# A change to a kernel

A Trainium2 kernel in Tile for eight cores. Each change is traced through the code before it is run; then its result is given, and at the end why.

## The inputs

From the reference program:

~~~python
kernel_name = 'mk_rec_standalone_d1_rec_r8_6adf0b'
_drawn_inputs = setup_float32
def setup_float32(seed: int=0):
    np.random.seed(seed)
    _w = jnp.asarray
    def _rec_inputs():
        import jax
        import jax.numpy as jnp
        _rk = jax.random.key(0)
        r_x = -0.000611745 + 1.00059 * jax.random.normal(jax.random.fold_in(_rk, 1), (512, 39, 64), jnp.float32)
        return r_x
    r_x = _rec_inputs()
    def _L0_rec_setup():
        import jax, jax.numpy as jnp
        import numpy as np
        B, M, D = (1024, 39, 64)
        H1, H2 = (128, 128)
        def _cin_forward(x, Ws):
            x0 = x
            h = x
            outs = []
            for W in Ws:
                h = jnp.einsum('bid,bjd,ijh->bhd', x0, h, W)
                outs.append(h)
            out = jnp.concatenate(outs, axis=1)
            return out.sum(axis=-1)
        key = jax.random.key(0)
        kx, k0, k1 = jax.random.split(key, 3)
        x = jax.random.normal(kx, (B, M, D), dtype=jnp.float32)
        W0 = jax.random.uniform(k0, (M, M, H1), minval=-0.05, maxval=0.05, dtype=jnp.float32)
        W1 = jax.random.uniform(k1, (M, H1, H2), minval=-0.05, maxval=0.05, dtype=jnp.float32)
        return {'x': x, 'W0': W0, 'W1': W1}
    _L0_rec_all = _L0_rec_setup()
    _L0_rec_in = {k: v for k, v in _L0_rec_all.items() if k in ('W0', 'W1')}
    del _L0_rec_all
    return {'r_x': r_x, 'L0_rec_W0': _L0_rec_in['W0'], 'L0_rec_W1': _L0_rec_in['W1']}
def setup_float32(seed=0):
    import zlib
    import numpy as np
    out = dict(_drawn_inputs(seed))
    spreads = {}
    factors = {}
    for name, (base, spread) in spreads.items():
        noise = np.random.default_rng([zlib.crc32(name.encode()), seed]).standard_normal(out[name].shape)
        drawn = base * np.exp(spread * noise) if base else spread * noise
        out[name] = jnp.asarray(drawn.astype(out[name].dtype))
    for name, factor in factors.items():
        out[name] = (out[name] * factor).astype(out[name].dtype)
    return out
def setup_inputs():
    return {k: jnp.asarray(v).astype(jnp.bfloat16) for k, v in setup_float32(0).items()}
~~~

## The kernel

This version passes the check below.

~~~python
import concourse.bass as bass
import concourse.tile as tile
from concourse import mybir
BF = mybir.dt.bfloat16
F32 = mybir.dt.float32
NB, M, D, H = 64, 39, 64, 128
XW = 60
NQ = 800
GT = 4
NG = 8
NS = 20
def input_shard_spec():
    return {"r_x": (("core_a", "core_b", "hbm"), None, None)}
def mkap(base, off, dims):
    return bass.AP(base.tensor, base.offset + off, [list(base.ap[0])] + [list(d) for d in dims])
ORDER = """
d:512 d:512 d:512 d:448 xm0:pe xe0:act d:512 d:320 xm1:pe p0.0:dve xe1:act p0.1:dve p0.2:dve p1.0:dve d:512 d:512 d:512 d:128
T0.0:pe p1.1:dve wa0:pe p0.3:dve te0.0:act p1.2:dve d:256 d:256 wa2:pe p0.4:dve we0:act wa1:pe p1.3:dve we2:act T0.1:pe p1.4:dve
xm2:pe we1:dve te0.1:act T0.2:pe xe2:dve d:256 d:256 wt0:pe te0.2:act p2.0:dve wt1:pe wv0:act T1.0:pe p2.1:dve wv1:act T1.1:pe
T1.2:pe te1.0:act p2.2:dve d:256 xm3:pe G0.0:pe te1.2:act p2.3:dve te1.1:act p2.4:dve T2.0:pe xe3:act ge0:dve te2.0:act T2.1:pe
p4.0:dve G1.0:pe te2.1:act p4.1:dve T2.2:pe p4.2:dve ge1:act T3.0:pe te2.2:act T3.1:pe xm4:pe te3.0:act p4.3:dve T3.2:pe G2.0:pe
xe4:dve te3.1:act p4.4:dve te3.2:act T4.0:pe ge2:dve T5.0:pe te4.0:act p6.0:dve T4.1:pe G3.0:pe te5.0:dve te4.1:act T4.2:pe
ge3:dve T5.1:pe te4.2:act p6.1:dve T5.2:pe te5.1:act W0:pe p6.2:dve te5.2:act G4.0:pe Wv0:act p6.3:dve p6.4:dve S0:pe ge4:act
T6.0:pe so0:act T7.0:pe te6.0.1:act te6.0.0:dve T6.1:pe G5.0:pe te7.0.1:act te7.0.0:dve te6.1.0:act te6.1.1:act T7.1:pe ge5:dve
T6.2:pe T7.2:pe te7.1.1:dve te7.1.0:act G6.0:pe te6.2:act te7.2:dve G7.0:pe G6.1:pe G7.1:pe G6.2:pe G7.2:pe ge6:dve ge7:act W1:pe
Wv1:act S1:pe so1:act
"""
def emit_all(tc, tasks, dummy):
    with tc.manual_schedule(engines={mybir.EngineType.PE, mybir.EngineType.DVE, mybir.EngineType.Activation}):
        for tok in ORDER.split():
            name, eng = tok.split(":")
            if name == "d":
                dummy(int(eng))
            else:
                tasks[name].emit(eng)
def kernel(tc, ins, outs):
    nc = tc.nc
    x, w0, w1 = ins["r_x"], ins["L0_rec_W0"], ins["L0_rec_W1"]
    out = outs[0]
    ALU = mybir.AluOpType
    COPY = mybir.ActivationFunctionType.Copy
    with (
        tc.sbuf_pool(name="const", bufs=1) as cp,
        tc.sbuf_pool(name="pp", bufs=3) as pp,
        tc.sbuf_pool(name="tp", bufs=4) as tp,
        tc.psum_pool(name="pst", bufs=3) as pst,
        tc.psum_pool(name="psg", bufs=1) as psg,
        tc.psum_pool(name="pss", bufs=1) as pss,
    ):
        xi = cp.tile([M, NB, D], BF, name="xi")
        wab = cp.tile([2 * M, M, H], BF, name="wab")
        w1s = cp.tile([H, M, H], BF, name="w1s")
        def xdma(eng, lo, hi):
            eng.dma_start(out=xi[:, lo:hi, :], in_=x[lo:hi, :, :].rearrange("b i d -> i b d"))
        xdma(nc.sync, 0, 8)
        xdma(nc.scalar, 8, 16)
        nc.sync.dma_start(out=wab[0:M, :, :], in_=w0[:, :, :])
        nc.sync.dma_start(out=wab[M:2 * M, 0:16, :], in_=w0[0:16, :, :].rearrange("a b h -> b a h"))
        nc.sync.dma_start(out=wab[M:2 * M, 16:39, :], in_=w0[16:39, :, :].rearrange("a b h -> b a h"))
        xdma(nc.sync, 16, 32)
        xdma(nc.sync, 32, 64)
        nc.sync.dma_start(out=w1s[:, :, :], in_=w1[:, :, :].rearrange("i j h -> j i h"))
        sel = cp.tile([2 * M, 58], BF, name="sel")
        nc.gpsimd.memset(sel[:], 0.0)
        for k in range(3):
            nc.gpsimd.affine_select(out=sel[:], in_=sel[:], pattern=[[1, 58]], compare_op=ALU.not_equal, fill=1.0, base=M * k - 19, channel_multiplier=-1)
        ident = cp.tile([128, 128], BF, name="ident")
        nc.gpsimd.memset(ident[:], 1.0)
        nc.gpsimd.affine_select(out=ident[:], in_=ident[:], pattern=[[1, 128]], compare_op=ALU.is_equal, fill=0.0, base=0, channel_multiplier=-1)
        stk = cp.tile([128, 32], BF, name="stk")
        nc.gpsimd.tensor_copy(stk[0:32, :], ident[0:32, 0:32])
        for k in range(1, 4):
            nc.gpsimd.tensor_copy(stk[32 * k:32 * k + 32, :], ident[32 * k:32 * k + 32, 32 * k:32 * k + 32])
        dm = cp.tile([128, 512], BF, name="dm")
        nc.vector.memset(dm[:].bitcast(mybir.dt.uint32), 0)
        xl = cp.tile([128, 32, XW], BF, name="xl")
        nc.vector.memset(xl[:, :, 58:60], 1.0)
        wq = cp.tile([128, NQ], BF, name="wq")
        nc.gpsimd.memset(wq[:, 640:800], 0.0)
        CS = [0, 128, 256, 384, 512, 640, 672]
        ws = cp.tile([128, 7, H], BF, name="ws")
        nc.gpsimd.memset(ws[:, 6, :], 0.0)
        gsb = cp.tile([128, 40, NB], BF, name="gsb")
        def evac(eng, dst, src):
            if eng == "act":
                nc.scalar.activation(dst, src, COPY)
            else:
                nc.vector.tensor_copy(dst, src)
        def evc(n):
            return {"act": (61 + n) / 1200.0 + 0.02, "dve": (62 + n) / 960.0 + 0.02}
        tasks = []
        class Task:
            def __init__(self, name, engs, prio, deps, emit, at=0.0, takes=None, frees=()):
                self.name, self.engs, self.prio, self.deps, self.emit = name, engs, prio, [d for d in deps if d], emit
                self.at, self.takes, self.frees, self.end, self.eng = at, takes, frees, None, None
                tasks.append(self)
        st = {}
        SEM = 0.12
        xev = {}
        for k, (t0, n, at) in enumerate(((0, 4, 11.05), (4, 4, 11.5), (8, 8, 15.3), (16, 8, 16.2), (24, 8, 16.2))):
            def mm(eng, t0=t0, n=n, k=k):
                ps = pss.tile([128, 8, 64], F32, name="ps_s")
                st["x", k] = ps
                for j in range(n):
                    t = t0 + j
                    nc.tensor.matmul(ps[:, j, 0:58], lhsT=xi[:, 2 * t:2 * t + 2, :].rearrange("p b d -> p (b d)"), rhs=sel[0:M, :], start=True, stop=True)
            def ev(eng, t0=t0, n=n, k=k):
                evac(eng, xl[:, t0:t0 + n, 0:58], st["x", k][:, 0:n, 0:58])
            g = t0 // 4
            m = Task(f"xm{k}", {"pe": 0.05 * n}, g - 3.0, [], mm, at=at, takes="pss")
            e = Task(f"xe{k}", evc(58 * n), g - 3.0, [m], ev, frees=("pss",))
            for t in range(t0, t0 + n):
                xev[t // 4] = e
        wadd = []
        wjobs = (((0, 1), "pst"), ((2, 3), "pst"), ((4,), "pss"))
        wm_b = []
        for k, (cs, pool) in enumerate(wjobs):
            def mb(eng, k=k, cs=cs, pool=pool):
                ps = st["w", k] = pst.tile([128, 2, 512], F32, name="ps_t") if pool == "pst" else pss.tile([128, 1, 512], F32, name="ps_s")
                for j, c in enumerate(cs):
                    for il in range(8 if c < 4 else 7):
                        nc.tensor.matmul(ps[:, j, 64 * il:64 * il + 58], lhsT=wab[:, 8 * c + il, :], rhs=sel[:, :], start=True, stop=True)
            def ev(eng, k=k, cs=cs):
                ps, n, c0 = st["w", k], len(cs), cs[0]
                ni = 8 if c0 < 4 else 7
                o = 19 + 8 * c0
                evac(eng, mkap(wq[:], c0 * 160 + 8, [[160, n], [8, NS - 1], [1, ni]]), mkap(ps[:, 0, :], o - 1, [[520, n], [-1, NS - 1], [65, ni]]))
                d0, s0 = mkap(wq[:], c0 * 160, [[160, n], [1, ni]]), mkap(ps[:, 0, :], o, [[520, n], [65, ni]])
                if eng == "act":
                    nc.scalar.activation(d0, s0, COPY, scale=0.5)
                else:
                    nc.vector.tensor_scalar_mul(d0, s0, 0.5)
            n = len(cs)
            m2 = Task(f"wa{k}", {"pe": 0.25 * n}, -3, [], mb, at=13.65 if k == 0 else 14.9, takes=pool)
            c1, c2 = evc(152 * n), evc(8 * n)
            wadd.append(Task(f"we{k}", {e: c1[e] + c2[e] for e in c1}, -3, [m2], ev, frees=(pool,)))
        wt, wsv = [], []
        for k, (a, b) in enumerate(((0, 4), (4, 7))):
            def wtm(eng, k=k, a=a, b=b):
                ps = st["wt", k] = pst.tile([128, 2, 512], F32, name="ps_t")[:, 0, 0:256].bitcast(BF).rearrange("p (c h) -> p c h", c=4) if k == 0 else pss.tile([128, 4, 128], BF, name="ps_s")
                for c in range(a, b):
                    nc.tensor.transpose(ps[:, c - a, :], wq[:, CS[c]:CS[c] + 128], ident[:, :])
            def wse(eng, k=k, a=a, b=b):
                ps = st["wt", k]
                if k == 0:
                    evac(eng, ws[:, 0:4, :], ps[:, 0:4, :])
                else:
                    evac(eng, ws[:, 4:6, :], ps[:, 0:2, :])
                    evac(eng, ws[96:128, 6, :], ps[96:128, 2, :])
            pool = "pst" if k == 0 else "pss"
            m = Task(f"wt{k}", {"pe": 0.1 * (b - a)}, -3, wadd, wtm, takes=pool)
            wsv.append(Task(f"wv{k}", evc(512), -3, [m], wse, frees=(pool,)))
        BATCH = {0: 1, 1: 1, 2: 2, 4: 2, 6: 2}
        pt = {}
        npend = {}
        for g0, n in BATCH.items():
            for k in range(5):
                def pr(eng, g0=g0, n=n, k=k):
                    if k == 0:
                        st["P", g0] = pp.tile([128, 8, NQ], BF, name="P")
                    xb = 19 + g0 * GT * XW + 8 * k
                    nc.vector.tensor_tensor(mkap(st["P", g0][:], 160 * k, [[NQ, n * GT], [8, NS], [1, 8]]),
                                            mkap(xl[:], xb, [[XW, n * GT], [0, NS], [1, 8]]),
                                            mkap(xl[:], xb, [[XW, n * GT], [-1, NS], [1, 8]]), ALU.mult)
                prev = pt.get((g0, k - 1))
                pt[g0, k] = Task(f"p{g0}.{k}", {"dve": (66 + n * GT * 80) / 960.0}, g0 - 2.5, [xev[g0], xev[g0 + n - 1], prev], pr,
                                 takes="pp" if k == 0 else None)
        gev = {}
        for g in range(NG):
            g0 = max(k for k in BATCH if k <= g)
            te = []
            tms = []
            for part, (a, b) in enumerate(((0, 3), (3, 6), (6, 7))):
                pool = "pst"
                def tm(eng, g=g, g0=g0, a=a, b=b, part=part):
                    if part == 0:
                        st["T", g] = tp.tile([128, 7, 2, GT, 40], BF, name="T")
                    P = st["P", g0]
                    ps = pst.tile([128, 2, 512], F32, name="ps_t")
                    st["t", g, part] = ps
                    for t in range(GT):
                        for c in range(a, b):
                            for h in range(2):
                                o = (c - a) * 160 + t * 40
                                nc.tensor.matmul(ps[:, h, o:o + 40], lhsT=P[64 * h:64 * h + 64, (g - g0) * GT + t, CS[c]:CS[c] + 128],
                                                 rhs=xl[64 * h:64 * h + 64, g * GT + t, 19:59], start=True, stop=True)
                def tv(eng, g=g, a=a, b=b, part=part):
                    n = b - a
                    evac(eng, st["T", g][:, a:b, :, :, :].rearrange("p c h t i -> p h c (t i)"),
                         st["t", g, part][:, :, 0:160 * n].rearrange("p h (c f) -> p h c f", c=n))
                m = Task(f"T{g}.{part}", {"pe": 0.30 if part < 2 else 0.1}, g + part * 0.01, [pt[g0, 2 if part == 0 else 4], tms[-1] if tms else None], tm, at=13.65,
                         takes=pool, frees=(("pp",) if part == 2 and (g == NG - 1 or g + 1 in BATCH) else ()))
                tms.append(m)
                if g >= 6 and part < 2:
                    def tvh(eng, h, g=g, a=a, b=b, part=part):
                        n = b - a
                        evac(eng, st["T", g][:, a:b, h, :, :].rearrange("p c t i -> p c (t i)"),
                             st["t", g, part][:, h, 0:160 * n].rearrange("p (c f) -> p c f", c=n))
                    te.append([Task(f"te{g}.{part}.{h}", evc(160 * (b - a)), g + part * 0.01, [m], lambda eng, h=h, f=tvh: f(eng, h), frees=((pool, 0.5),)) for h in range(2)])
                else:
                    te.append([Task(f"te{g}.{part}", evc(320 * (b - a)), g + part * 0.01, [m], tv, frees=((pool, 1),))])
            def gm(eng, g=g, part=0):
                T = st["T", g]
                if part == 0:
                    st["G", g] = (psg.tile([128, 512], F32, name="ps_g") if g % 2 == 0 else pss.tile([128, 512], F32, name="ps_s"))[:, 0:320].rearrange("p (h t i) -> p h t i", h=2, t=GT)
                ps = st["G", g]
                for c in ((0, 1, 2), (3, 4, 5), (6,))[part]:
                    nc.tensor.matmul(ps[:, :, :, :].rearrange("p h t i -> p (h t i)"), lhsT=ws[:, c, :],
                                     rhs=T[:, c, :, :, :].rearrange("p h t i -> p (h t i)"), start=c == 0, stop=c == 6)
            def gv(eng, g=g):
                evac(eng, mkap(gsb[:], 8 * g, [[1, 2], [2, GT], [NB, 40]]), st["G", g][:, :, :, :])
            m = None
            gb = "psg" if g % 2 == 0 else "pss"
            if g < 6:
                m = Task(f"G{g}.0", {"pe": 1.155}, g + 1.2, te[0] + te[1] + te[2] + wsv, lambda eng, f=gm: [f(eng, part=p) for p in range(3)], takes=gb)
            else:
                for part in range(3):
                    m = Task(f"G{g}.{part}", {"pe": 0.165 if part == 2 else 0.495}, g + 1.2, te[part] + wsv + [m], lambda eng, p=part, f=gm: f(eng, part=p), takes=gb if part == 0 else None)
            gev[g] = Task(f"ge{g}", evc(320), g, [m], gv, frees=((gb, 1),))
        mine = [cp.tile([32, 256], BF, name=f"mine{k}") for k in range(2)]
        for hf in range(2):
            def om(eng, hf=hf):
                ps = st["o", hf] = pst.tile([128, 2, 512], F32, name="ps_t")
                for i in range(M):
                    q = i % 4
                    nc.tensor.matmul(ps[32 * q:32 * q + 32, 0, 0:128], lhsT=gsb[:, i, 32 * hf:32 * hf + 32], rhs=w1s[:, i, :],
                                     start=i < 4, stop=i >= M - 4, tile_position=(0, 32 * q))
            def ov(eng, hf=hf):
                st["op", hf] = cp.tile([128, 128], BF, name=f"op{hf}")
                evac(eng, st["op", hf][:, :], st["o", hf][:, 0, 0:128])
            def os(eng, hf=hf):
                ps = st["o", hf]
                nc.tensor.matmul(ps[0:32, 1, 0:128], lhsT=gsb[:, 39, 32 * hf:32 * hf + 32], rhs=ident[:, :], start=True, stop=True, tile_position=(0, 0))
                nc.tensor.matmul(ps[0:32, 1, 128:256], lhsT=stk[:, :], rhs=st["op", hf][:, :], start=True, stop=True, tile_position=(0, 0))
            def oe(eng, hf=hf):
                evac(eng, mine[hf][:, :], st["o", hf][0:32, 1, 0:256])
            pr = 6.5 if hf == 0 else -5
            m = Task(f"W{hf}", {"pe": 0.75}, pr, [gev[g] for g in range(4 * hf, 4 * hf + 4)], om, at=23.5, takes="pst")
            v = Task(f"Wv{hf}", evc(128), pr, [m], ov)
            m2 = Task(f"S{hf}", {"pe": 0.2}, pr, [v], os)
            Task(f"so{hf}", evc(256), pr, [m2], oe, frees=("pst",))
        def dummy(n):
            nc.tensor.matmul(scr[:, 0:n], lhsT=dm[:, 0:128], rhs=dm[:, 0:n], start=True, stop=True)
        scr = psg.tile([128, 512], F32, name="ps_g")
        emit_all(tc, {t.name: t for t in tasks}, dummy)
        every = cp.tile([32, 2, 8, 256], BF, name="every")
        for hf in range(2):
            with tc.collective(replica_groups=[list(range(8))], shared_outs=[every[:, hf, :, :]], sems=1) as cc:
                (recv,) = cc.sems
                cc.remote_dma_broadcast_einops(every[:, hf, :, :], mine[hf][:], remote_sem=recv, repeat="R p f -> S p R f")
                cc.wait_inc(recv, 16, acquire=[every[:, hf, :, :]])
            nc.sync.dma_start(out=out[:, :].rearrange("(r h p) f -> h p r f", r=8, h=2)[hf], in_=every[:, hf, :, :])
~~~

## The check

Each version is built for the chip and then run in the instruction-level simulator with its race detector on. The run must end, and the outputs must be finite and agree with the reference within bounds. A version can fail by a data race, a semaphore race, a deadlock, NaN or inf, wrong values, a read of memory that it has not written, or a refusal by the build. The simulator fills memory that was never written with NaN and refuses most reads of bytes that still belong to an earlier tile. Tile gives a tile its slot at its first write; tiles of one tag take their slots in the order in which the code first writes them, while other ready work may be reordered; a deadlock over slots is found when the kernel is built.

## Change 1, to the kernel above

~~~diff
--- before.py
+++ after.py
@@ -14,16 +14,16 @@
 def mkap(base, off, dims):
     return bass.AP(base.tensor, base.offset + off, [list(base.ap[0])] + [list(d) for d in dims])
 ORDER = """
-d:512 d:512 d:512 d:448 xm0:pe xe0:act d:512 d:320 xm1:pe p0.0:dve xe1:act p0.1:dve p0.2:dve p1.0:dve d:512 d:512 d:512 d:128
-T0.0:pe p1.1:dve wa0:pe p0.3:dve te0.0:act p1.2:dve d:256 d:256 wa2:pe p0.4:dve we0:act wa1:pe p1.3:dve we2:act T0.1:pe p1.4:dve
-xm2:pe we1:dve te0.1:act T0.2:pe xe2:dve d:256 d:256 wt0:pe te0.2:act p2.0:dve wt1:pe wv0:act T1.0:pe p2.1:dve wv1:act T1.1:pe
-T1.2:pe te1.0:act p2.2:dve d:256 xm3:pe G0.0:pe te1.2:act p2.3:dve te1.1:act p2.4:dve T2.0:pe xe3:act ge0:dve te2.0:act T2.1:pe
-p4.0:dve G1.0:pe te2.1:act p4.1:dve T2.2:pe p4.2:dve ge1:act T3.0:pe te2.2:act T3.1:pe xm4:pe te3.0:act p4.3:dve T3.2:pe G2.0:pe
-xe4:dve te3.1:act p4.4:dve te3.2:act T4.0:pe ge2:dve T5.0:pe te4.0:act p6.0:dve T4.1:pe G3.0:pe te5.0:dve te4.1:act T4.2:pe
-ge3:dve T5.1:pe te4.2:act p6.1:dve T5.2:pe te5.1:act W0:pe p6.2:dve te5.2:act G4.0:pe Wv0:act p6.3:dve p6.4:dve S0:pe ge4:act
-T6.0:pe so0:act T7.0:pe te6.0.1:act te6.0.0:dve T6.1:pe G5.0:pe te7.0.1:act te7.0.0:dve te6.1.0:act te6.1.1:act T7.1:pe ge5:dve
-T6.2:pe T7.2:pe te7.1.1:dve te7.1.0:act G6.0:pe te6.2:act te7.2:dve G7.0:pe G6.1:pe G7.1:pe G6.2:pe G7.2:pe ge6:dve ge7:act W1:pe
-Wv1:act S1:pe so1:act
+d:512 d:512 d:512 d:448 xm0:pe xe0:dve p0.0:dve d:512 d:384 xm1:pe p0.1:dve xe1:act p0.2:dve p0.3:dve p1.0:dve d:512 d:512 d:512
+d:96 T0.0:pe wa0:pe p0.4:dve te0.0:act p1.1:dve d:192 T0.1:pe p1.2:dve we0:act wa2:pe p1.3:dve wa1:pe te0.1:act we2:dve T1.0:pe
+p1.4:dve xm2:pe we1:act te1.0:dve T1.1:pe xe2:act wt0:pe te1.1:act wt1:pe p2.0:dve T1.2:pe p2.1:dve wv1:act p2.2:dve wv0:act d:256
+d:256 d:256 d:256 d:256 d:160 T0.2:pe p2.3:dve xm3:pe te0.2:act p3.0:dve d:160 T2.0:pe xe3:act p2.4:dve G0.0:pe te1.2:act p3.1:dve
+te2.0:act p3.2:dve p3.3:dve T2.1:pe ge0:act p4.0:dve T3.0:pe te2.1:act T2.2:pe G1.0:pe p3.4:dve p4.1:dve te2.2:act te3.0:act
+T3.1:pe p4.2:dve G2.0:pe ge1:act p4.3:dve te3.1:act p4.4:dve T3.2:pe ge2:act xm4:pe te3.2:dve T4.0:pe xe4:act T4.1:pe te4.0:dve
+T4.2:pe G3.0:pe te4.1:act p6.0:dve te4.2:act T5.0:pe p6.1:dve ge3:act T5.1:pe te5.0:act G4.0:pe p6.2:dve te5.1:act p6.3:dve
+T5.2:pe T6.0:pe ge4:act te5.2:dve W0:pe te6.0.0:act p6.4:dve te6.0.1:act T7.0:pe Wv0:dve T6.1:pe te7.0.1:dve S0:pe te6.1.1:act
+G5.0:pe te6.1.0:dve so0:act te7.0.0:act T7.1:pe ge5:act T6.2:pe T7.2:pe G6.0:pe te7.1.1:act te6.2:dve te7.2:act G7.0:pe
+te7.1.0:act G6.1:pe G7.1:pe G6.2:pe G7.2:pe ge6:dve ge7:act W1:pe Wv1:act S1:pe so1:act
 """
 def emit_all(tc, tasks, dummy):
     with tc.manual_schedule(engines={mybir.EngineType.PE, mybir.EngineType.DVE, mybir.EngineType.Activation}):
@@ -67,10 +67,11 @@
         ident = cp.tile([128, 128], BF, name="ident")
         nc.gpsimd.memset(ident[:], 1.0)
         nc.gpsimd.affine_select(out=ident[:], in_=ident[:], pattern=[[1, 128]], compare_op=ALU.is_equal, fill=0.0, base=0, channel_multiplier=-1)
-        stk = cp.tile([128, 32], BF, name="stk")
-        nc.gpsimd.tensor_copy(stk[0:32, :], ident[0:32, 0:32])
+        stk = cp.tile([128, 128], BF, name="stk")
+        nc.gpsimd.memset(stk[:, 32:128], 0.0)
+        nc.gpsimd.tensor_copy(stk[0:32, 0:32], ident[0:32, 0:32])
         for k in range(1, 4):
-            nc.gpsimd.tensor_copy(stk[32 * k:32 * k + 32, :], ident[32 * k:32 * k + 32, 32 * k:32 * k + 32])
+            nc.gpsimd.tensor_copy(stk[32 * k:32 * k + 32, 0:32], ident[32 * k:32 * k + 32, 32 * k:32 * k + 32])
         dm = cp.tile([128, 512], BF, name="dm")
         nc.vector.memset(dm[:].bitcast(mybir.dt.uint32), 0)
         xl = cp.tile([128, 32, XW], BF, name="xl")
@@ -119,7 +120,8 @@
                 ps = st["w", k] = pst.tile([128, 2, 512], F32, name="ps_t") if pool == "pst" else pss.tile([128, 1, 512], F32, name="ps_s")
                 for j, c in enumerate(cs):
                     for il in range(8 if c < 4 else 7):
-                        nc.tensor.matmul(ps[:, j, 64 * il:64 * il + 58], lhsT=wab[:, 8 * c + il, :], rhs=sel[:, :], start=True, stop=True)
+                        i = 8 * c + il
+                        nc.tensor.matmul(ps[:, j, 64 * il + i:64 * il + i + 20], lhsT=wab[:, i, :], rhs=sel[:, i:i + 20], start=True, stop=True)
             def ev(eng, k=k, cs=cs):
                 ps, n, c0 = st["w", k], len(cs), cs[0]
                 ni = 8 if c0 < 4 else 7
@@ -131,7 +133,7 @@
                 else:
                     nc.vector.tensor_scalar_mul(d0, s0, 0.5)
             n = len(cs)
-            m2 = Task(f"wa{k}", {"pe": 0.25 * n}, -3, [], mb, at=13.65 if k == 0 else 14.9, takes=pool)
+            m2 = Task(f"wa{k}", {"pe": 0.21 * n}, -3, [], mb, at=13.65 if k == 0 else 14.9, takes=pool)
             c1, c2 = evc(152 * n), evc(8 * n)
             wadd.append(Task(f"we{k}", {e: c1[e] + c2[e] for e in c1}, -3, [m2], ev, frees=(pool,)))
         wt, wsv = [], []
@@ -150,7 +152,7 @@
             pool = "pst" if k == 0 else "pss"
             m = Task(f"wt{k}", {"pe": 0.1 * (b - a)}, -3, wadd, wtm, takes=pool)
             wsv.append(Task(f"wv{k}", evc(512), -3, [m], wse, frees=(pool,)))
-        BATCH = {0: 1, 1: 1, 2: 2, 4: 2, 6: 2}
+        BATCH = {0: 1, 1: 1, 2: 1, 3: 1, 4: 2, 6: 2}
         pt = {}
         npend = {}
         for g0, n in BATCH.items():
@@ -225,13 +227,13 @@
                     q = i % 4
                     nc.tensor.matmul(ps[32 * q:32 * q + 32, 0, 0:128], lhsT=gsb[:, i, 32 * hf:32 * hf + 32], rhs=w1s[:, i, :],
                                      start=i < 4, stop=i >= M - 4, tile_position=(0, 32 * q))
+                nc.tensor.matmul(ps[0:32, 1, 0:128], lhsT=gsb[:, M, 32 * hf:32 * hf + 32], rhs=ident[:, :], start=True, stop=True, tile_position=(0, 0))
             def ov(eng, hf=hf):
                 st["op", hf] = cp.tile([128, 128], BF, name=f"op{hf}")
                 evac(eng, st["op", hf][:, :], st["o", hf][:, 0, 0:128])
             def os(eng, hf=hf):
-                ps = st["o", hf]
-                nc.tensor.matmul(ps[0:32, 1, 0:128], lhsT=gsb[:, 39, 32 * hf:32 * hf + 32], rhs=ident[:, :], start=True, stop=True, tile_position=(0, 0))
-                nc.tensor.matmul(ps[0:32, 1, 128:256], lhsT=stk[:, :], rhs=st["op", hf][:, :], start=True, stop=True, tile_position=(0, 0))
+                ps, w = st["o", hf], 32 if hf else 128
+                nc.tensor.matmul(ps[0:w, 1, 128:256], lhsT=stk[:, 0:w], rhs=st["op", hf][:, :], start=True, stop=True, tile_position=(0, 0))
             def oe(eng, hf=hf):
                 evac(eng, mine[hf][:, :], st["o", hf][0:32, 1, 0:256])
             pr = 6.5 if hf == 0 else -5
~~~

### Trace

1. The diff, hunk by hunk.
 - `ORDER`: new sequence for PE, DVE and ACT. It touches every pool tag (`ps_t` 3 slots, `ps_g` 1, `ps_s` 1, `P` 3, `T` 4) and the dummy widths, and adds tokens `p3.0` to `p3.4`.
 - `stk`: `[128, 32]` becomes `[128, 128]`; memset of columns 32:128, copies into columns 0:32.
 - `mb`: each product now writes 20 columns, at `64*il + i`, from `sel[:, i:i+20]`.
 - `wa` cost 0.25 to 0.21.
 - `BATCH`: groups 2 and 3 get a `P` tile each.
 - `om`/`os`: the `ident` product into bank 1 moves from `os` to `om`; the `stk` product has width 128 for `hf=0`, 32 for `hf=1`.

2. Are all tasks in `ORDER`, and each once? `emit_all` looks up `tasks[name]`. `BATCH` keys 0, 1, 2, 3, 4, 6 give p0, p1, p2, p3, p4, p6, each with .0 to .4, and all thirty tokens occur. The tokens xm/xe 0 to 4, wa/we 0 to 2, wt/wv 0 to 1, T0 to T7 with .0 to .2, te0 to te5 with three parts, and te6/te7 with .0.0, .0.1, .1.0, .1.1, .2 occur. So do G0.0 to G5.0, G6 and G7 with three parts, ge0 to ge7, and W, Wv, S, so for both halves. No name is missing or unknown.

3. Does any reader come before its writer in the emission? That would read `st[...]` too early or read unwritten bytes.
 - `p0.0` follows `xe0` (tiles 0 to 3). `p0.1` stands between `xm1` and `xe1` but reads only tiles 0 to 3. `p1.0` follows `xe1`.
 - `p2.0` and `p3.0` follow `xe2` (t 8 to 15). `p4.0` follows `xe3` (16 to 23). `p6.0` follows `xe4` (24 to 31).
 - A `.0` part of T reads P columns up to 384, covered by k=0..2 (480 columns). T0.0 is after p0.3, T1.0 after p1.2, T2.0 after p2.2, T3.0 after p3.3, T4.0 after p4.2, T6.0 after p6.3. The `.1` parts read up to column 768, which needs k=4: T0.1 after p0.4, T1.1 after p1.4, T2.1 after p2.4, T3.1 after p3.4, T4.1 after p4.4, T6.1 after p6.4.
 - `wt0` follows we0, we2, we1. G0.0 follows te0.0, te0.1, te0.2, wv1, wv0. G1.0 follows te1.2; G2.0 te2.2; G3.0 te3.2; G4.0 te4.2; G5.0 te5.2. G6.1 and G7.1 follow both halves of te6.1 and te7.1. W0 follows ge0 to ge3, W1 follows ge4 to ge7.

 Every dependency points backwards in one sequence.

4. `ps_t` slots: can a fourth be asked for with three live?
 - First trips: T0.0 (1), wa0 (2), te0.0 (1), T0.1 (2), we0 (1), wa1 (2), te0.1 (1), T1.0 (2), we1 and te1.0 (0), T1.1 (1), wt0 (2), te1.1 (1), T1.2 (2), wv0 (1), T0.2 (2), te0.2 (1), T2.0 (2), te1.2 and te2.0 (0).
 - Middle: T2.1, T3.0 (2), te2.1 (1), T2.2 (2), te2.2 and te3.0 (0), T3.1, te3.1, T3.2, te3.2 (0), T4.0, T4.1 (2), te4.0, T4.2 (2), te4.1, te4.2 (0).
 - End: T5.0, T5.1 (2), te5.0, te5.1 (0), T5.2, T6.0 (2), te5.2 (1), W0 (2), te6.0.0 and te6.0.1 (1), T7.0 (2), T6.1 (3), then te6.1.1/te6.1.0, so0 and te7.0.1/te7.0.0 (0), T7.1, T6.2, T7.2 (3), all evacuated before W1.

 The peak is 3, which equals `bufs=3`. W0 is released by so0, whose predecessors Wv0 and S0 are earlier tokens. No cycle.

5. `ps_s` (one slot): xm0/xe0, xm1/xe1, wa2/we2, xm2/xe2, wt1/wv1, xm3/xe3, G1/ge1, xm4/xe4, G3/ge3, G5/ge5, G7/ge7. Each reader stands before the next writer: we2 before xm2, xe2 before wt1, wv1 before xm3, ge1 before xm4, xe4 before G3.0. `ps_g`: `scr`, G0, G2, G4, G6. Is there a dummy after G0.0, which would still need the slot of `scr`? The last one is `d:160` before T2.0, and G0.0 comes later. ge0 precedes G2.0, ge2 precedes G4.0, ge4 precedes G6.0. Closed.

6. `P` now has six tiles in three slots. p3.0 needs P0 or P1 gone: T0.2, the last reader of P0, is emitted just before, and T1.2, the last reader of P1, overtook it. p4.0 needs P0 and P1 gone: T0.2 and T1.2 are past. p6.0 needs P2 or P3 gone: T2.2 and T3.2 are past. For g=3, `g0 = max(...)` gives 3 and the index `(g - g0) * GT` is 0, inside the four written rows; for g=5 it is 4 in P4, whose `n` is 2. `T`, four slots: te4.0 follows G0.0, te5.0 follows G1.0, te6.0.0 follows G2.0, and te7.0.1 follows G3.0. No block on slots.

7. `mb` narrowed. Does `ev` read a column nobody wrote? With i = 8c + il, the written columns in a block are i to i+19. The first copy reads `o-1` = 18+8c0, plus 520j, plus 65il, minus s. Since 520 = 512+8 and 65 = 64+1, the in-block column is i+18-s with s=0..18, so i to i+18. The scaled copy reads i+19.
 - First, c=0, il=0: columns 0 to 19, reads 18 down to 0, and 19.
 - Middle, c=3, il=7, i=31: written 448+31 to 448+50; reads 448+49 down to 448+31, and 448+50.
 - Last, c=4, il=6, i=38: written 384+38 to 384+57; `sel[:, 38:58]` ends exactly at 58.

 Reads equal writes. Could an envelope of the read pattern hurt? The old form left columns 58 to 63 of each block unwritten, inside that same envelope, and its stepped reads skipped them.

8. Does `start=True` by the later small products damage the earlier ones in the bank? The Trainium skill's PSUM page says that the first-matmul flag clears written-bits over the bank and not data, so earlier blocks keep their values, and none accumulates. An odd `i` starts the bf16 operand 2 bytes past a 4-byte boundary; the skill's SBUF page asks only for element alignment.

9. `stk`. Columns 32:128 come from the memset, columns 0:32 of each 32-partition block from the copies of the diagonal blocks of `ident`. All 128 columns are written under the same name before `S0`. The tile grows by 192 bytes per partition, and no sum is needed.

10. `om` and `os`. `ps[0:32, 1, 0:128]` is written in `om` while bank 0 has just ended its four column-tile groups. Its flag acts on bank 1 only, and bank 0 is `ps[:, 0, :]`, exactly 2 KiB. It reads `gsb[:, 39, 32hf:32hf+32]`, written by the `[NB, 40]` pattern of ge4hf to ge4hf+3, which precede W. Then `os` writes `ps[0:128, 1, 128:256]` with `start=True`: the bits of bank 1 go over all quadrants, the data in columns 0:128 stay, and neither result accumulates. Output partitions 32 to 127 receive zeros that nobody reads, since `oe` takes `[0:32, 1, 0:256]`. Output rows 0 to 31 use `stk` columns 0:32, so the sum over the four blocks is unchanged.

11. Is the width-128 product legal? K=128, M=128, N=128, fp32 output of 512 bytes within one bank, position (0, 0) matching start partition 0. All TensorE products here start at row tile 0 in this bank, so the row-tile collision does not apply. DVE reads bank 0 in `Wv0`, and `S0` waits for its `op0` output; `so0` waits on `S0`.

12. Engine pairs on one bank: te6/te7 halves on ACT and DVE take `h` 0 and 1, which are different banks of the tile. The G6 and G7 groups interleave in different banks, `ps_g` and `ps_s`. Nothing in the collective, the semaphores or the DMAs changes.

13. Weighing: no fault was found. The riskiest accesses are the narrowed `ps` columns, closed by the identity of i..i+19 with the `mkap(ps..., o - 1, [[520, n], [-1, NS - 1], [65, ni]])` and `o` reads, and the three-slot peak at T6.1 and T7.2, closed by so0 and the te tokens before T7.1. The remaining doubt is a builder check on the wide `tile_position` product. The forecast is a pass.

Verdict before the run: it passes the check (chance of passing: 92 in 100).

### Result

The version passed the check.

## Why change 1 passed

A near version read memory that it had not written, or went out of bounds:

~~~text
concourse.bass_interp.WorkerFailure: Worker process crashed during simulation: 1 (exit code 1), 2 (exit code 1), 3 (exit code 1), 4 (exit code 1), 5 (exit code 1), 6 (exit code 1), 7 (exit code 1), 8 (exit code 1)
Worker 1 raised RuntimeError: Attempt to read data for sbuf tensor gsb_151 (id: 16) accessed memory that's partially uninitialized
(The other workers' errors are in this exception's `raised`, and on stderr.)
~~~

From that version to this one:

~~~diff
--- before.py
+++ after.py
@@ -82,6 +82,5 @@
         ws = cp.tile([128, 7, H], BF, name="ws")
         nc.gpsimd.memset(ws[:, 6, :], 0.0)
-        gsb = cp.tile([128, 42, NB], BF, name="gsb")
-        nc.gpsimd.memset(gsb[:, 40:42, :], 0.0)
+        gsb = cp.tile([128, 40, NB], BF, name="gsb")
         def evac(eng, dst, src):
             if eng == "act":
@@ -229,4 +228,5 @@
                     nc.tensor.matmul(ps[32 * q:32 * q + 32, 0, 0:128], lhsT=gsb[:, i, 32 * hf:32 * hf + 32], rhs=w1s[:, i, :],
                                      start=i < 4, stop=i >= M - 4, tile_position=(0, 32 * q))
+                nc.tensor.matmul(ps[0:32, 1, 0:128], lhsT=gsb[:, M, 32 * hf:32 * hf + 32], rhs=ident[:, :], start=True, stop=True, tile_position=(0, 0))
             def ov(eng, hf=hf):
                 st["op", hf] = cp.tile([128, 128], BF, name=f"op{hf}")
@@ -234,5 +234,4 @@
             def os(eng, hf=hf):
                 ps, w = st["o", hf], 32 if hf else 128
-                nc.tensor.matmul(ps[0:w, 1, 0:128], lhsT=mkap(gsb[:], 39 * NB + 32 * hf, [[1, w]]), rhs=ident[:, :], start=True, stop=True, tile_position=(0, 0))
                 nc.tensor.matmul(ps[0:w, 1, 128:256], lhsT=stk[:, 0:w], rhs=st["op", hf][:, :], start=True, stop=True, tile_position=(0, 0))
             def oe(eng, hf=hf):
~~~

The place most easily broken is the wide first-half product in `os`, where `w` is 128 for `hf=0`. The passing version widens only the `stk` product. Its stationary operand `stk[:, 0:w]` is fully written: columns 32:128 by `memset(stk[:, 32:128], 0.0)`, columns 0:32 by the copies from `ident`. The `gsb` product moved to `om` and stays narrow: `lhsT=gsb[:, M, 32 * hf:32 * hf + 32]`.

For `hf=0` that is columns 0:32 of row 39, written by `ge0` to `ge3`, since each `gv` fills columns `8 * g` to `8 * g + 7`. All four stand before `W0` in `ORDER`.

The near version widened this operand too: `mkap(gsb[:], 39 * NB + 32 * hf, [[1, w]])`. For `hf=0` it reads elements 2496 to 2623, which is all 64 columns of row 39 and all 64 of row 40. The memset of rows 40:42 covered only the second part. In the same `ORDER`, `ge4` precedes `S0`, but `ge5`, `ge6` and `ge7` follow it, so columns 40 to 63 of row 39 were unwritten.

The message names `gsb_151` as partially uninitialized. It does not name the instruction, but the two diffed versions differ in their `gsb` reads only in the row-39 product, and its wide form at `S0` is the only one that reaches columns not yet written. The deciding rule, that unwritten SBUF may as a rule not be read, comes from the check and the message.

The trace in hindsight. The forecast was right. Step 10 decided it, by tying `gsb[:, 39, 32hf:32hf+32]` to ge4hf to ge4hf+3 and by keeping the unused output rows 32 to 127 away from `oe`. Step 9 closed the matching question for the widened `stk`. The pass settles the doubt in step 13 about a builder check on the wide `tile_position` product, and agrees with step 4 that the slots of `ps_t` do not deadlock; it does not show the peak of three itself. Step 13 ranked other accesses as riskiest, while the near version failed on a `gsb` read. The chip was not run.

To carry over. When a matmul's stationary operand is widened for output rows that nobody keeps, check that every added column is written before that matmul in the schedule, including columns of the same row that later tasks fill; zeroing only the rows beyond does not cover them.
